# A change to a kernel

A Trainium2 kernel in raw Bass. Each change is traced through the code before it is run; then its result is given, and at the end why.

## The inputs

The reference program's inputs, by name, type and shape:

~~~text
L0_attn_x: float32 [4, 1024, 128]
L0_attn_W_in: float32 [128, 512]
L0_attn_conv_w: float32 [256, 4]
L0_attn_conv_b: float32 [256]
L0_attn_W_xproj: float32 [256, 40]
L0_attn_W_dt: float32 [8, 256]
L0_attn_b_dt: float32 [256]
L0_attn_A_log: float32 [256, 16]
L0_attn_D: float32 [256]
L0_attn_W_out: float32 [256, 128]
L0_ffn_wg: float32 [128, 8]
L0_ffn_w1: float32 [8, 128, 512]
L0_ffn_b1: float32 [8, 512]
L0_ffn_w2: float32 [8, 512, 128]
L0_ffn_b2: float32 [8, 128]
L1_attn_Wq: float32 [128, 128]
L1_attn_Wk: float32 [128, 128]
L1_attn_Wv: float32 [128, 128]
L1_attn_Wo: float32 [128, 128]
L1_attn_Wf1: float32 [128, 8]
L1_attn_Wf2: float32 [8, 128]
L1_attn_Wg1: float32 [128, 8]
L1_attn_Wg2: float32 [8, 128]
L1_attn_norm_weight: float32 [128]
L1_ffn_phi_w: float32 [2048, 128]
L1_ffn_phi_b: float32 [2048]
L1_ffn_expert_w: float32 [64, 128, 128]
L1_ffn_expert_b: float32 [64, 128]
~~~

## The kernel

This version passes the check below. Parts that the changes do not touch are left out, as marked.

~~~python
from contextlib import ExitStack
import numpy as np
import concourse.bass as bass
from concourse import mybir
F32 = mybir.dt.float32
BF16 = mybir.dt.bfloat16
U32 = mybir.dt.uint32
ALU = mybir.AluOpType
ACT = mybir.ActivationFunctionType
AX = mybir.AxisListType.X
P = 128
CHUNK = 512
EPS = 1e-5
LOWEST = -3.0e38
BATCH, TIME, D = 4, 1024, 128
TOKENS = BATCH * TIME
TILES = TOKENS // P
PER_BATCH = TIME // P
# ... lines 19 to 21 left out
E, K, H = 8, 2, 512
# ... lines 23 to 33 left out
NEXP, PSLOT = 64, 32
SOFT = NEXP * PSLOT
ST = SOFT // P
EPT = P // PSLOT
NH = NEXP // 2
UNITS = 2 * TILES
RING = 4
HW = SOFT // 2
# ... lines 42 to 50 left out
SP = 4
# ... lines 52 to 62 left out
def build(nc, a, out, disp, ytok, bvals, vrows, lrows):
    with ExitStack() as ctx:
        def sb(name, shape, dt=F32):
            return ctx.enter_context(nc.sbuf_tensor(name, shape, dt))
        sems = {}
        def sem(name):
            if name not in sems:
                sems[name] = ctx.enter_context(nc.semaphore(name))
            return sems[name]
# ... lines 72 to 77 left out
        X = sb("X", [P, TILES, D])
        XN = sb("XN", [P, TILES, ROW])
        XT = sb("XT", [P, BATCH, CONV_PAD + TIME])
        ps = ctx.enter_context(nc.psum_tensor("ps", [P, 8, CHUNK], F32))
        loads = [[], []]
        def resident(name, shape, src, dt=F32):
            t = sb("c_" + name, shape, dt)
            full = t[tuple(slice(None) for _ in shape)]
            loads[name not in ("ident", "rev", "wg", "row_id")].append((full, src))
            return t
        ident = resident("ident", [P, P], a["k_ident"])
# ... lines 89 to 92 left out
        b2 = resident("b2", [P, E, D], a["L0_ffn_b2"].partition_broadcast(P))
# ... lines 94 to 101 left out
        phiT = sb("c_phiT", [P, SOFT])
# ... lines 103 to 108 left out
        Wfg1 = resident("Wfg1", [P, P], a["h_Wfg1"])
        Wfg2 = resident("Wfg2", [P, 2, D], a["h_Wfg2"])
        norm_w = resident("norm_w", [P, 1], a["h_norm_w"])
# ... lines 112 to 117 stand in the diff
        eps = sb("eps", [P, 1])
        zero = sb("zero", [P, ROW])
        diag_D = sb("diag_D", [P, DT, P])
        W_bc3 = sb("W_bc3", [P, DT, LOW])
        one_row = sb("one_row", [P, LOW], BF16)
        A_neg = sb("A_neg", [P, DT, DS])
        stats = sb("stats", [P, TILES, 6])
        ln_s = sb("ln_s", [P, 9, TILES])
        stage = sb("stage", [P, HALVES, CHUNK])
        ARENA = 120 * 256
        arena = sb("arena", [P, ARENA])
        class Cut:
            def __init__(self):
                self.at = 0
            def __call__(self, shape, dt=F32):
                n = int(np.prod(shape))
# ... lines 134 to 146 left out
        cut = Cut()
        cut.at = ARENA - 6 * P
        setup_at = cut.at
        tri_f = cut([P])
# ... lines 151 to 156 stand in the diff
        dtile = cut([EC, PER_CHUNK, ROW])
        dT = stage
        hT = cut([EC, HB, CHUNK])
# ... lines 160 to 175 left out
        cut = Cut()
# ... lines 177 to 182 left out
        BCs = cut([TOKENS], BF16)
# ... lines 184 to 188 left out
        cut.at = 0
# ... lines 190 to 196 left out
        cut = Cut()
# ... lines 198 to 202 left out
        cut.at = NEXP * D + ST * D
# ... lines 204 to 216 left out
        vb.append(cut([TIME]))
# ... lines 218 to 220 left out
        cut = Cut()
        We = cut([NEXP, D])
        Lc = cut([RING, HW])
        mxC = [cut([TILES, PSLOT])]
        eb_at = cut.at
        eb = cut([ST, D])
        Ed = cut([RING, HW])
        Dd = cut([RING, HW])
# ... lines 229 to 233 left out
        mxC.append(cut([TILES, PSLOT]))
        cut.at = NEXP * D
        Yt = cut([ST, D])
        Lt = [cut([SOFT])]
        cut.at = eb_at
        Ec_last = cut([ST, P])
        Ec = [cut([ST, P]) for _ in range(RING - 1)] + [Ec_last]
        slotX = cut([SOFT])
# ... lines 242 to 247 stand in the diff
        part = [b2[:, j, :] for j in range(2)]
        lnz = b2[:, 2, :]
        Rz = [b2[:, 3 + j, :] for j in range(3)]
        def pbank(i, n=1):
            return ps[:, i, :] if n == 1 else ps[:, i:i + n, :].rearrange("p a b -> p (a b)")
# ... lines 253 to 259 left out
        def over(t, n):
            return t.unsqueeze(2).to_broadcast([t.shape[0], t.shape[1], n])
# ... lines 262 to 273 left out
        def stored_rows(s, u):
            return 16 * (2 + (UNITS // RING + 1) * s + u // RING + 1)
        def value_rows_stored(g):
            return 16 * (3 + (UNITS // RING if g < RING else 0))
        def loaded_rows(s, t):
            return 16 * (1 + SCANS // NB + (TILES + HD * BATCH) // NB * s + t // NB + 1)
# ... lines 280 to 312 left out
        def _(sp_):
            def tokens_in(b):
                sp_.dma_start(X[:, PER_BATCH * b:PER_BATCH * (b + 1), :],
                              a["L0_attn_x"][b].rearrange("(j p) d -> p j d", p=P)).then_inc(sem(f"row_in{b}"), 16)
            def clear_wide(t, name):
                n = 8 * t.shape[1]
                sp_.dma_start(t.rearrange("(p a c) d -> p a (c d)", p=P, c=8),
                              blank[:, 0:n].unsqueeze(1).to_broadcast([P, SLOTS // P // 8, n])).then_inc(sem(name), 16)
# ... lines 321 to 328 left out
            def clear(t, name):
                width = t.shape[1]
                sp_.dma_start(t.rearrange("(p a) d -> p a d", p=P),
                              zero[:, 0:width].unsqueeze(1).to_broadcast([P, SLOTS // P, width])).then_inc(sem(name), 16)
            for dst, src in loads[1]:
                sp_.dma_start(dst, src).then_inc(sem("consts1"), 16)
            def experts(m, k):
# ... lines 336 to 349 left out
                def rows(chunk, c, turned):
# ... lines 351 to 363 left out
                for c in range(EC):
                    rows(c, c, 0)
# ... lines 366 to 372 left out
                for g in range(TILES // GROUP):
                    sp_.dma_start(yg[:, GROUP * g:GROUP * (g + 1), :, :], yv[:, GROUP * g:GROUP * (g + 1), :, :])\
                        .then_inc(sem(f"got{g}"), 16)
# ... lines 376 to 386 left out
            for g in range(SCANS):
# ... lines 388 to 390 left out
                sp_.dma_start(Bs[:, g % NB, :], bvals[n, TIME * b:TIME * (b + 1)].partition_broadcast(P)).then_inc(sem(f"row_in{g % NB}"), 16)
            sp_.wait_ge(sem("scan_sum"), SCANS)
            sp_.dma_start(phiT[:, :], a["h_phi_wT"]).then_inc(sem("consts1"), 16)
            stage_end(sp_, 2)
            sp_.wait_ge(sem("phi_ps"), 4)
# ... lines 396 to 411 stand in the diff
                    if t >= len(Lt):
                        sp_.wait_ge(sem("LT"), 2 * (TILES * s + t - len(Lt) + 1))
                    elif q in (1, 2):
                        sp_.wait_ge(sem("xns"), TILES * s + TILES // 2 * q)
                    elif q == 3:
                        sp_.wait_ge(sem("Ed"), UNITS * (s + 1))
                        sp_.wait_ge(sem("Es"), UNITS * (s + 1))
                        sp_.wait_ge(sem("mD"), UNITS * (s + 1))
# ... lines 420 to 425 stand in the diff
                    half = slice(CHUNK * h, CHUNK * (h + 1))
                    sp_.wait_ge(sem("v_s"), 2 * b + h + 1)
                    sp_.dma_start(vrows[b][:, half], v_s[:, b % 2, half]).then_inc(sem(f"got{2 * b + h}"), 16)
                for h in range(HALVES):
                    sp_.wait_ge(sem(f"got{2 * b + h}"), value_rows_stored(2 * b + h))
                rows_by_v = vrows[b].rearrange("(h v) t -> v h t", v=HD)
                for v in range(HD):
# ... lines 433 to 435 left out
                    sp_.dma_start(vb[n % NB], rows_by_v[v].unsqueeze(1).to_broadcast([HEADS, HD, TIME]))\
                        .then_inc(sem(f"row_in{n % NB}"), 16)
# ... lines 438 to 453 left out
        def _(pool):
# ... lines 455 to 493 left out
            def step_size(v):
                b, h = v // 2, v % 2
                pool.wait_ge(sem("sp3"), v + 1)
                for d in range(DT):
                    part = slice(CHUNK * d, CHUNK * (d + 1))
                    pool.tensor_tensor(dlt[d][:, b * TIME + CHUNK * h:b * TIME + CHUNK * (h + 1)], sp_relu[:, v % SP, part],
                                       sp_ln[:, v % SP, part], ALU.add).then_inc(sem("delta"), 1)
            def input_term(g):
                b, d, n = unit(g)
                hold(pool, sem("dtu"), g // DS + 1)
                hold(pool, sem(f"row_in{g % NB}"), 16 * (g // NB + 2))
                if g >= NW:
                    hold(pool, sem("scan_sum"), g + 1 - NW)
                pool.tensor_tensor(w[g % NW], dtu[:, g // DS % 2, :], Bs[:, g % NB, :], ALU.mult).then_inc(sem("scan_in"), 1)
            def output_term(g):
                hold(pool, sem("scan"), g + 1)
                hold(pool, sem("Cs"), g // 2 + 1)
                pool.tensor_tensor(w[g % NW], w[g % NW], Cs[:, g // 2 % 2, :], ALU.mult).then_inc(sem("term_pool"), 1)
# ... lines 512 to 526 left out
            def soft(s, k, beside=None):
                base = UNITS * s
                def normalise(u, r):
                    hold(pool, sem("rD"), u + 1)
                    if not below(u, RING):
                        hold(pool, sem("slotX"), u + 1 - RING)
                    pool.tensor_tensor(Dd[:, r, :].rearrange("p (n q) -> p n q", q=PSLOT),
                                       Ed[:, r, :].rearrange("p (n q) -> p n q", q=PSLOT),
                                       over(rD[:, r, :], PSLOT), ALU.mult).then_inc(sem("Dd"), 1)
                def shift(u, r):
# ... lines 537 to 539 left out
                    pool.tensor_tensor(Ed[:, r, PSLOT * NA:].rearrange("p (n q) -> p n q", q=PSLOT),
                                       Lc[:, r, PSLOT * NA:].rearrange("p (n q) -> p n q", q=PSLOT),
                                       over(mD[:, r, NA:], PSLOT), ALU.add).then_inc(sem("Es"), 1)
# ... lines 543 to 546 left out
                        if beside and r == 1 and below(i, 1):
                            beside()
                        if not below(RING * i + r, 2):
                            normalise(u - 2, (r - 2) % RING)
# ... lines 551 to 562 stand in the diff
                pool.wait_ge(sem(f"row_in{n % NB}"), 16 * (SCANS // NB + 2 + (TILES + n) // NB))
                if v == 0:
                    pool.wait_ge(sem("kq"), 4 * b + 2)
                if n == IN_COMBINE:
# ... lines 567 to 569 left out
                pool.tensor_tensor(kv[n % NKV], k_s[:, b % 2, :], vb[n % NB], ALU.mult).then_inc(sem("scan_in"), 1)
            def query_term(n):
# ... lines 572 to 574 left out
                pool.tensor_tensor(kv[n % NKV], kv[n % NKV], q_s[:, n // HD % 2, :], ALU.mult).then_inc(sem("term_pool"), 1)
            def heads(y):
                for h in range(HALVES):
# ... lines 578 to 580 left out
                    pool.tensor_tensor(nrm[:, h, :], og[:, y % 2, CHUNK * h:CHUNK * (h + 1)], rms[:, h, :], ALU.mult)\
# ... lines 582 to 598 left out
        def _(act):
            chain = Chain(act, "act_chain")
# ... lines 601 to 617 left out
            def ln_copies(n, b, h, bank):
                c = 2 * b + h
                if n in KEPT:
                    hold(act, sem("ln_x"), 8 * n + c + 1)
                    act.activation(XN[:, ds(4 * c, 4), 0:D], stage[:, h, :].rearrange("p (j d) -> p j d", d=D),
                                   ACT.Copy).then_inc(sem("ln_keep"), 1)
                hold(act, sem("ln_T"), 8 * n + c + 1)
                rows = P - 1 if n == 3 else P
                act.activation(XT[0:rows, ds(b, 1), CONV_PAD + CHUNK * h:CONV_PAD + CHUNK * (h + 1)].rearrange("p a t -> p (a t)"),
                               pbank(bank)[0:rows, :], ACT.Copy).then_inc(sem("ln_XT"), 1)
# ... lines 628 to 640 left out
            def first_taps(v, h):
                for d in range(DT):
# ... lines 643 to 645 left out
                    act.activation(cacc[:, d, :], tap(d, h, 0), ACT.Copy, scale=conv_w[:, d, 0:1]).then_inc(sem(f"tap{d}"), 1)
            def experts(m, k):
# ... lines 648 to 654 left out
                if m == 0:
                    act.wait_ge(sem("consts1"), 16 * len(loads[1]))
# ... lines 657 to 663 left out
                def evac_T(v, c):
                    hold(act, sem("d_T"), v + 1)
                    act.activation(dT[:, c, :], pbank(c), ACT.Copy).then_inc(sem("dT"), 1)
# ... lines 667 to 716 left out
            def low_rank(v, b, h):
                hold(act, sem("bc_ps"), v + 1)
                act.activation(BCs[0:96, ds(b * TIME + CHUNK * h, CHUNK)], pbank(6 + h)[0:96, :], ACT.Copy).then_inc(sem("dts"), 1)
                if below(v, 1):
                    act.wait_ge(sem("ones"), 8)
                act.activation(dts[0:LOW - 96, ds(b, 1), CHUNK * h:CHUNK * (h + 1)].rearrange("p a t -> p (a t)"),
                               pbank(6 + h)[96:LOW, :], ACT.Copy).then_inc(sem("dts"), 1)
# ... lines 724 to 739 left out
            def output_gate(g):
# ... lines 741 to 745 left out
                act.activation(Cs[:, g // 2 % 2, :], pbank(0, 2), ACT.Copy).then_inc(sem("Cs"), 1)
# ... lines 747 to 763 left out
            def soft(s, k, beside=None, ahead=None):
                base = UNITS * s
                def copy_xt(t, r):
                    if not below(t, 2):
                        hold(act, sem("L"), base + 2 * t - 2)
                    act.activation(xts[:, r, :], XT[:, ds(t // PER_BATCH, 1), ds(CONV_PAD + (P * t) % TIME, P)]
                                   .rearrange("p a t -> p (a t)"), ACT.Copy).then_inc(sem("xts"), 1)
                def copy_xn(t, r):
                    if not below(t, 2):
                        hold(act, sem("slotX"), base + 2 * t - 2)
                    act.activation(xns[:, r, :], XN[:, ds(t, 1), 0:D].rearrange("p a d -> p (a d)"),
                                   ACT.Copy).then_inc(sem("xns"), 1)
                def copy_L(u, r):
                    hold(act, sem("L"), base + u + 1)
                    if not below(u, RING):
                        hold(act, sem("Es"), base + u + 1 - RING)
                        hold(act, sem("mD"), base + u + 1 - RING)
                        hold(act, sem(f"got{r}"), stored_rows(s, 0) - 16 + 16 // RING * (u - r))
                    act.activation(Lc[:, r, :], pbank(2 * (r % 2), 2), ACT.Copy).then_inc(sem("Lc"), 1)
                def units(i):
                    last = isinstance(i, int) and i == UNITS // RING - 1
                    for r in range(RING):
# ... lines 786 to 802 left out
                        act.activation(Ed[:, r, PSLOT * NA:], Ed[:, r, PSLOT * NA:], ACT.Exp).then_inc(sem("Ed"), 1)
# ... lines 804 to 818 left out
                def slots_root(h):
                    act.wait_ge(sem("slot_v"), 2 * s + h + 1)
                    chain(act.activation(slotB[:, 1024 * h:1024 * (h + 1)], pbank(4 + 2 * h, 2), ACT.Ln, bias=eps[:, :]))
# ... lines 822 to 830 left out
                def exp_T(t, p):
# ... lines 832 to 834 left out
                        act.wait_ge(sem("Yt"), 4 * (s + 1))
                    if p == 0 and t >= RING:
                        act.wait_ge(sem("Y"), v + 1 - RING)
                    act.activation(Ec[t % RING][:, 8 * p:8 * (p + 1), :].rearrange("p a b -> p (a b)"), pbank(2 * p, 2), ACT.Exp)\
                        .then_inc(sem("Ec"), 1)
                def inverse_sum(t):
                    v = first + t
                    act.wait_ge(sem("total"), v + 1)
                    act.activation(lnz, pbank(4)[:, 0:P], ACT.Ln).then_inc(sem("lnz"), 1)
                    act.wait_ge(sem("lnz"), v + 1)
# ... lines 845 to 850 stand in the diff
                exp_T(0, 1)
                slots_root(0)
                slots_root(1)
                exp_T(1, 0)
# ... lines 855 to 873 left out
                act.activation(Wo[:, :], Wo[:, :], ACT.Copy, scale=norm_w[:, 0:1]).then_inc(sem("Wo_w"), 1)
# ... lines 875 to 885 left out
            def value_rows(x):
                if x >= 2:
                    act.preload_act_table(ACT.Sigmoid)
                for h in range(HALVES):
                    act.wait_ge(sem("v_ps"), 2 * x + h + 1)
                    if x >= 2:
                        act.wait_ge(sem(f"got{2 * (x - 2) + h}"), value_rows_stored(2 * (x - 2) + h))
                    act.activation(v_s[:, x % 2, CHUNK * h:CHUNK * (h + 1)], gla_bank(x, "v", h), ACT.Copy).then_inc(sem("v_s"), 1)
            def low_rows(x):
                for h in range(HALVES):
                    act.wait_ge(sem("low_ps"), 2 * x + h + 1)
                    act.activation(low[:, h, :], gla_bank(x, "low", h), ACT.Copy).then_inc(sem("low"), 1)
# ... lines 898 to 918 left out
            def forget_bank(b):
# ... lines 920 to 924 left out
                act.activation(pbank(0, 2), f_s, ACT.Copy).then_inc(sem("f_bank"), 1)
            def query_bank(b):
# ... lines 927 to 929 left out
                act.activation(pbank(2, 2), q_s[:, b % 2, :], ACT.Copy).then_inc(sem("q_bank"), 1)
# ... lines 931 to 1017 left out
        def _(dve):
            chain = Chain(dve, "dve_chain")
# ... lines 1020 to 1031 left out
            def ln_shift(n, c):
                dve.wait_ge(sem("ln_rstd"), 8 * n + c + 1)
                dve.scalar_tensor_tensor(ln_s[:, 0, 4 * c:4 * (c + 1)], ln_s[:, 4, 4 * c:4 * (c + 1)], -1.0,
                                         ln_s[:, 7, 4 * c:4 * (c + 1)], ALU.mult, ALU.mult).then_inc(sem("ln_shift"), 1)
# ... lines 1036 to 1069 left out
            def locate(m, r, q=0):
# ... lines 1071 to 1091 left out
                dve.tensor_tensor(put_at[:, TILES * q + PER_CHUNK * c0:TILES * q + PER_CHUNK * c1], slot[:, q, ts], far[:, q, ts],
                                  ALU.add).then_inc(sem("slots"), 1)
            def number_rows():
                chain(dve.tensor_copy(XN[:, :, D], row_id[:, :]))
# ... lines 1096 to 1101 left out
            for c in range(CHUNKS):
                if c % 2 == 0:
                    dve.wait_ge(sem(f"row_in{c // 2}"), 16)
                ln_statistics(0, c)
                if c == 1:
                    dve.wait_ge(sem("consts0"), 16 * len(loads[0]))
                    chain(dve.tensor_scalar(tri[:, :], tri_f, -1.0, None, ALU.add))
# ... lines 1109 to 1118 left out
            def derive():
                dve.wait_ge(sem("consts1"), 16 * len(loads[1]))
                for d in range(DT):
                    dve.tensor_scalar(diag_D[:, d, :], ident[:, :], D_skip[:, d:d + 1], None, ALU.mult)
                dve.tensor_copy(W_bc3[:, :, 96:96 + RANK], W_x[:, :, 0:RANK])
                dve.memset(W_bc3[:, :, 96 + RANK:97 + RANK], 0.0)
                dve.tensor_copy(W_bc3[:, :, 97 + RANK:LOW], W_x[:, :, RANK:RANK + DS])
                chain(dve.memset(one_row[:, :], 0.0))
# ... lines 1127 to 1132 stand in the diff
                d21, e2, den, gt1, gt2 = g1[4], g1[5], g1[6], g1[7], g1[8]
                ok = g64[1].rearrange("p (a b) -> p a b", b=TILES)
                dve.tensor_tensor(d21, g1[1], g1[0], ALU.subtract).then_inc(sem("gates"), 1)
                chain(dve.tensor_scalar(ok, place, CAP + 0.5, None, ALU.is_lt))
                dve.wait_ge(sem("g_exp"), m + 1)
                chain(dve.tensor_scalar(den, e2, 1.0, None, ALU.add))
                chain(dve.reciprocal(gt1, den))
                chain(dve.tensor_tensor(gt2, e2, gt1, ALU.mult))
                for q, g in enumerate((gt1, gt2)):
                    chain(dve.scalar_tensor_tensor(gate[:, q, :], g, 0.5, ok[:, q, :], ALU.mult, ALU.mult))
# ... lines 1143 to 1145 left out
                for g in range(TILES // PUT):
                    dve.wait_ge(sem(f"put{g}"), 16 * PUT * (K * m + 1))
                    ids = XN[:, PUT * g:PUT * (g + 1), D]
                    dve.tensor_scalar(ids, ids, 1.0, None, ALU.add).then_inc(sem("second"), 1)
                sbase = 16 * m
                def places(v, r, loaded, used):
                    rows = dtile[:, r % 2, :, D]
# ... lines 1153 to 1155 left out
                    dve.tensor_scalar(empty[:, r, :], rows, 0.5, FAR, ALU.is_lt, ALU.mult).then_inc(sem("empty"), 1)
                    dve.wait_ge(sem("empty"), v + 1)
                    dve.scalar_tensor_tensor(y_at[:, PER_CHUNK * r:PER_CHUNK * (r + 1)], rows, -1.0, empty[:, r, :], ALU.add, ALU.add)\
                        .then_inc(sem("y_at"), 1)
                def add_bias(n, r, e):
                    dve.wait_ge(sem("l2"), done(m, n))
                    dve.tensor_tensor(yo[:, r, :, :], pbank(6 + r % 2).rearrange("p (j d) -> p j d", d=D),
                                      b2[:, ds(e, 1), :].to_broadcast([P, PER_CHUNK, D]), ALU.add).then_inc(sem("y_out"), 1)
# ... lines 1164 to 1168 left out
                def chunks(i, first, last=False):
                    for r in range(YR):
                        p, c = r // 2, r % 2
                        v = sbase + 4 * i + r
                        for hb in (1, 3):
                            dve.wait_ge(sem("l1"), HB * v + hb + 1)
                            dve.tensor_scalar(hT[:, c, hb, :], pbank(2 + hb),
                                              b1[:, ds(2 * i + p, 1), hb:hb + 1].rearrange("p a b -> p (a b)"), 0.0,
                                              ALU.add, ALU.max).then_inc(sem("hT_dve"), 1)
# ... lines 1178 to 1207 left out
            def split_bc(v, b, h):
# ... lines 1209 to 1212 left out
                dve.tensor_tensor(bcf[0:96, :], pbank(6 + h)[0:96, :], S[0:96, :], ALU.subtract).then_inc(sem("bc_rest"), 1)
# ... lines 1214 to 1217 left out
                dve.tensor_tensor(S[64:96, :], bcf[64:96, :], bcm[64:96, :], ALU.subtract).then_inc(sem("BCs"), 1)
            def project(b, first):
                for h in range(HALVES):
                    v = 2 * b + h
                    for j in range(1, DCONV):
                        for d in range(DT):
                            dve.wait_ge(sem(f"tap{d}"), 3 * v + j)
                            dve.scalar_tensor_tensor(cacc[:, d, :], tap(d, h, j), conv_w[:, d, j:j + 1], cacc[:, d, :],
                                                     ALU.mult, ALU.add).then_inc(sem(f"conv{d}" if j == DCONV - 1 else f"tap{d}"), 1)
# ... lines 1227 to 1229 left out
            def magnitude(v):
# ... lines 1231 to 1236 left out
                dve.scalar_tensor_tensor(sp_ln[:, v % SP, :], sp_relu[:, v % SP, :], -2.0, x, ALU.mult, ALU.add).then_inc(sem("sp1"), 1)
# ... lines 1238 to 1247 left out
            def spread_steps_times_u(q):
# ... lines 1249 to 1251 left out
                dve.tensor_tensor(dtu[:, q % 2, :], pbank(0, 2), uc[:, d, b, :], ALU.mult).then_inc(sem("dtu"), 1)
# ... lines 1253 to 1257 left out
            def output_term(g):
                dve.wait_ge(sem("scan"), g + 1)
                dve.wait_ge(sem("bc"), g + 2)
                dve.tensor_tensor(w[g % NW], w[g % NW], pbank(0, 2), ALU.mult).then_inc(sem("term_dve"), 1)
            def gated(q):
                b, d = q // DT, q % DT
                dve.wait_ge(sem("scan_sum"), DS * (q + 1))
                dve.tensor_tensor(uc[:, d, b, :], pbank(6, 2), zs[:, d, b, :], ALU.mult).then_inc(sem("yz"), 1)
# ... lines 1266 to 1299 left out
            def soft(s, k, beside=None):
                base = UNITS * s
                def maxima(u, t, r):
                    dve.wait_ge(sem("Lc"), u + 1)
                    if not below(u, RING):
                        dve.wait_ge(sem("Es"), u + 1 - RING)
                    dve.tensor_reduce(mD[:, r, :], Lc[:, r, :].rearrange("p (n q) -> p n q", q=PSLOT), AX, ALU.max, negate=True)\
                        .then_inc(sem("mD"), 1)
                    dve.tensor_reduce(mxC[r % 2][:, ds(t, 1), :].rearrange("p a q -> p (a q)"),
                                      pbank(2 * (r % 2), 2).rearrange("p (n q) -> p q n", q=PSLOT), AX, ALU.max)\
                        .then_inc(sem("mxC"), 1)
                def sums(u, r):
                    dve.wait_ge(sem("Ed"), u + 1)
                    dve.tensor_reduce(sD[:, r, NA:], Ed[:, r, PSLOT * NA:].rearrange("p (n q) -> p n q", q=PSLOT), AX, ALU.add)\
# ... lines 1314 to 1316 left out
                def units(i):
                    for r in range(RING):
                        u = base + RING * i + r
                        maxima(u, 2 * i + r // 2, r)
                        if not below(RING * i + r, 1):
                            sums(u - 1, (r - 1) % RING)
                        if beside and r == 1 and below(i, 1):
                            beside()
# ... lines 1325 to 1331 stand in the diff
                                      ALU.max, ALU.min).then_inc(sem("clipped"), 1)
                for h in range(2):
                    dve.wait_ge(sem("slot_m"), 2 * s + h + 1)
                    dve.tensor_tensor(slotA[:, 1024 * h:1024 * (h + 1)], slotX[:, 1024 * h:1024 * (h + 1)], pbank(4 + 2 * h, 2),
                                      ALU.subtract).then_inc(sem("slot_c"), 1)
                first = TILES * s
# ... lines 1338 to 1346 stand in the diff
                        .then_inc(sem("C"), 1)
                def residual(t0, t1):
                    dve.wait_ge(sem("Y"), first + t1)
                    xb = X[:, t0:t1, :]
                    at = t0 % PER_CHUNK
                    dve.scalar_tensor_tensor(xb, token_bank(s, t0)[:, P * at:P * (at + t1 - t0)].rearrange("p (j d) -> p j d", d=D), 0.5,
                                             xb, ALU.mult, ALU.add).then_inc(sem("s_add"), 1)
# ... lines 1354 to 1358 left out
                def slot_scale(h):
                    dve.wait_ge(sem("slot_r"), 2 * s + h + 1)
                    dve.tensor_tensor(slotA[:, 1024 * h:1024 * (h + 1)], slotA[:, 1024 * h:1024 * (h + 1)],
                                      slotB[:, 1024 * h:1024 * (h + 1)], ALU.mult).then_inc(sem("slot_n"), 1)
                tree(0)
                slot_scale(0)
                slot_scale(1)
                tree(1)
                weigh(0)
# ... lines 1368 to 1374 stand in the diff
                for t in range(FIRST, TILES):
                    weigh(t - 2)
                    c, step = (t - PER_CHUNK - LAG) // PER_CHUNK, (t - PER_CHUNK - LAG) % PER_CHUNK
# ... lines 1378 to 1381 left out
                    tree(t)
# ... lines 1383 to 1397 left out
            def silu_kq(x, j):
                t, c = ((k_s, 1.0), (q_s, float(HD) ** -0.5))[j]
                for h in range(HALVES):
                    dve.wait_ge(sem("kq_sig"), 4 * x + 2 * j + h + 1)
                    dve.scalar_tensor_tensor(t[:, x % 2, CHUNK * h:CHUNK * (h + 1)], gla_bank(x, "kq"[j], h), c, sg[:, h, :], ALU.mult, ALU.mult)\
# ... lines 1403 to 1410 left out
            def query_term(n):
                dve.wait_ge(sem("scan"), SCANS + n + 1)
                dve.wait_ge(sem("q_bank"), n // HD + 1)
                dve.tensor_tensor(kv[n % NKV], kv[n % NKV], pbank(2, 2), ALU.mult).then_inc(sem("term_dve"), 1)
            def gated(y):
                dve.wait_ge(sem("scan_sum"), SCANS + HD * (y + 1))
                dve.tensor_tensor(og[:, y % 2, :], g_s[:, y % 2, :], pbank(4, 2), ALU.mult).then_inc(sem("og"), 1)
            def attended(c):
                dve.wait_ge(sem("a_out"), c + 1)
                xb = X[:, 4 * c:4 * (c + 1), :]
                dve.tensor_tensor(xb, xb, pbank(6 + c % 2).rearrange("p (j d) -> p j d", d=D), ALU.add).then_inc(sem("a_add"), 1)
# ... lines 1422 to 1476 left out
        def _(pe):
            pe.wait_ge(sem("ones"), 7)
            pe.wait_ge(sem("consts0"), 16 * len(loads[0]))
# ... lines 1480 to 1534 left out
            def experts(m, k):
# ... lines 1536 to 1587 left out
                def weigh(g):
                    pe.wait_ge(sem(f"got{g}"), 16 * (m + 1))
# ... lines 1590 to 1675 left out
            def add(g):
# ... lines 1677 to 1729 left out
            pe.wait_ge(sem("consts1"), 16 * (len(loads[1]) + 1))
# ... lines 1731 to 1734 left out
            def soft(s, k, beside=None):
                base = UNITS * s
                pe.wait_ge(sem("consts1"), 16 * (len(loads[1]) + 2))
                pe.wait_ge(sem("x_one"), 16 * (s + 1))
                def logits(u, t, r):
# ... lines 1740 to 1742 left out
                    if not below(u, 2):
                        pe.wait_ge(sem("Lc"), u - 1)
                        pe.wait_ge(sem("mxC"), u - 1)
# ... lines 1746 to 1749 left out
                def gather(u, t, r, start, stop):
# ... lines 1751 to 1757 left out
                    ins.then_inc(sem("slotX"), 1)
# ... lines 1759 to 1770 left out
                for r in range(RING):
                    gather(base + UNITS - RING + r, TILES - 2 + r // 2, r, False, r >= 2)
                for h in range(2):
                    pe.wait_ge(sem("clipped"), 2 * s + h + 1)
                    for c in range(2):
                        at = 1024 * h + CHUNK * c
                        ins = pe.matmul(pbank(4 + 2 * h + c), mean_w[:, :], slotX[:, at:at + CHUNK], start=True, stop=True)
                    ins.then_inc(sem("slot_m"), 1)
                def slot_squares(h):
                    pe.wait_ge(sem("slot_sq"), 2 * s + h + 1)
                    for c in range(2):
                        at = 1024 * h + CHUNK * c
# ... lines 1783 to 1801 stand in the diff
                    pe.wait_ge(sem("tree"), v + 1)
                    if v:
                        pe.wait_ge(sem("Rz"), v)
                    if t == 0:
                        pe.wait_ge(sem("slot_r"), 2 * s + 1)
                    if t == 1:
                        pe.wait_ge(sem("Yt"), 4 * s + 1)
                    pe.matmul(pbank(4)[:, 0:P], same_p[:, :], part[t % 2], start=True, stop=True).then_inc(sem("total"), 1)
                def combine(t):
                    v, c, at = first + t, t // PER_CHUNK, t % PER_CHUNK
                    if t == 0:
                        pe.wait_ge(sem("Yt"), 4 * (s + 1))
# ... lines 1814 to 1817 left out
                    pe.wait_ge(sem("C"), v + 1)
                    for j in range(ST):
                        ins = pe.matmul(token_bank(s, t)[:, P * at:P * (at + 1)], Ec[t % RING][:, j, :], Yt[:, j, :],
                                        start=(j == 0), stop=(j == ST - 1))
# ... lines 1822 to 1828 stand in the diff
                        for t in range(4):
                            for j in range(EPT):
                                n = EPT * (4 * g + t) + j
                                ins = pe.matmul(pbank(4 + g)[PSLOT * j:PSLOT * (j + 1), P * t:P * (t + 1)],
# ... lines 1833 to 1838 stand in the diff
                turn_logits(1)
                total(0)
                slot_outputs()
                turn_logits(2)
# ... lines 1843 to 1867 left out
            def values(x, halves=range(HALVES)):
                for h in halves:
                    if x == 0:
                        pe.wait_ge(sem("Ec"), 2 * TILES - 1)
# ... lines 1872 to 1879 left out
            def low_rank(x):
                for h in range(HALVES):
                    if x:
                        pe.wait_ge(sem("v_s"), 2 * x + h + 1)
                    else:
                        pe.wait_ge(sem("Ec"), 2 * TILES)
# ... lines 1886 to 1999 left out
def constants():
    i = np.arange(P)
    f = np.float32
    hs = np.zeros((P, HD, P), f)
# ... lines 2004 to 2006 left out
    return {
        "k_ident": np.eye(P, dtype=f),
        "k_tri": (i[:, None] <= i[None, :]).astype(f),
# ... lines 2010 to 2015 stand in the diff
        "k_head_mean": (i[:, None] // HD == i[None, :] // HD).astype(f) / HD,
        "k_head_sum": hs,
    }
def kernel(**inputs):
    import concourse.bacc as bacc
    from concourse.bass_utils import run_bass_kernel_spmd
    arr = {k: np.ascontiguousarray(v) for k, v in inputs.items()}
    col = lambda v: np.ascontiguousarray(v.reshape(-1, P).T)
    arrays = {k: arr[k] for k in (
        "L0_attn_x", "L0_attn_W_in", "L0_attn_conv_w", "L0_attn_W_xproj", "L0_attn_A_log", "L0_attn_W_out", "L0_ffn_wg",
        "L0_ffn_w1", "L0_ffn_w2", "L0_ffn_b2", "L1_attn_Wq", "L1_attn_Wk", "L1_attn_Wv", "L1_attn_Wo", "L1_ffn_phi_b", "L1_ffn_expert_w", "L1_ffn_expert_b")}
    arrays["h_b1"] = np.ascontiguousarray(arr["L0_ffn_b1"].reshape(E, HB, P).transpose(2, 0, 1))
    arrays["h_Wfg1"] = np.zeros((P, P), arr["L1_attn_Wf1"].dtype)
    arrays["h_Wfg1"][:, :HD], arrays["h_Wfg1"][:, HD:2 * HD] = arr["L1_attn_Wf1"], arr["L1_attn_Wg1"]
    arrays["h_Wfg2"] = np.zeros((P, 2, D), arr["L1_attn_Wf2"].dtype)
    arrays["h_Wfg2"][:HD, 0], arrays["h_Wfg2"][HD:2 * HD, 1] = arr["L1_attn_Wf2"], arr["L1_attn_Wg2"]
    arrays["h_conv_b"] = col(arr["L0_attn_conv_b"])
    arrays["h_W_dt"] = np.zeros((P, DI), arr["L0_attn_W_dt"].dtype)
    arrays["h_W_dt"][:RANK], arrays["h_W_dt"][RANK] = arr["L0_attn_W_dt"], arr["L0_attn_b_dt"]
    arrays["h_D"] = col(arr["L0_attn_D"])
    arrays["h_phi_wT"] = np.ascontiguousarray(arr["L1_ffn_phi_w"].T)
# ... lines 2037 to 2045 left out
    ytok = [nc.dram_tensor(f"token_outputs{m}", (K * TOKENS, D), F32, kind="Internal").ap() for m in range(2)]
    bvals = nc.dram_tensor("input_gates", (DS, TOKENS), F32, kind="Internal").ap()
    vrows = nc.dram_tensor("value_rows", (BATCH, D, TIME), F32, kind="Internal").ap()
    lrows = nc.dram_tensor("logit_rows", (TOKENS, SOFT), F32, kind="Internal").ap()
# ... lines 2050 to 2052 left out
~~~

## The check

Each version is built for the chip and then run in the instruction-level simulator with its race detector on. The run must end, and the outputs must be finite and agree with the reference within bounds. A version can fail by a data race, a semaphore race, a deadlock, NaN or inf, wrong values, a read of memory that it has not written, or a refusal by the build. The simulator fills memory that was never written with NaN and refuses most reads of bytes that still belong to an earlier tile.

## Change 1, to the kernel above

~~~diff
--- before.py
+++ after.py
@@ -112,6 +112,8 @@
         head_mean = resident("head_mean", [P, P], a["k_head_mean"])
         tri = sb("tri", [P, P], BF16)
         row32 = sb("row32", [96, 32], BF16)
+        identb = sb("identb", [P, P], BF16)
+        half_rows_of = sb("half_rows_of", [P, 2, P], BF16)
         onesb = sb("onesb", [P, P], BF16)
         mean_w = sb("mean_w", [P, P])
         segs = sb("segs", [P, 44 * E])
@@ -151,6 +153,8 @@
         row32_f = cut([32])[0:96, :]
         loads[0].append((tri_f, a["k_tri"]))
         loads[1].append((row32_f, a["k_row32"]))
+        halves_f = cut([2, PSLOT])
+        loads[1].append((halves_f, a["k_row_halves"]))
         cut = Cut()
         w1s = cut([2, H])
         w2s = cut([2, HB, D])
@@ -242,6 +246,9 @@
         slotA = cut([SOFT])
         slotB = cut([SOFT])
         Lt.append(cut([SOFT]))
+        mCT = cut([TOKENS // 2], BF16)
+        mCs = b2[:, :, :].rearrange("p a b -> p (a b)").bitcast(BF16).rearrange("p (t h q) -> p t h q", h=2, q=2 * PSLOT)
+        sums8 = slotX[:, 0:8 * P].rearrange("p (a b) -> p a b", b=P)
         XN_flat = XN[:, :, :].rearrange("p a b -> p (a b)")
         half_rows = TILES // 2 * ROW
         Lt = [Lt[1], XN_flat[:, 0:SOFT], XN_flat[:, half_rows:half_rows + SOFT], Lt[0]]
@@ -396,16 +403,15 @@
             sp_.dma_start(phiT[P - 1:P, :], a["L1_ffn_phi_b"].rearrange("(a e) -> a e", a=1)).then_inc(sem("consts1"), 16)
             experts(1, 2)
             def soft(s):
-                sp_.dma_start(We, a["L1_ffn_expert_w"].rearrange("n d h -> d n h")).then_inc(sem("we"), 16)
                 ebs = a["L1_ffn_expert_b"].rearrange("(s j) h -> j s h", j=EPT)
-                for j in range(EPT):
-                    sp_.dma_start(eb[PSLOT * j:PSLOT * (j + 1), :, :], ebs[j].partition_broadcast(PSLOT))\
-                        .then_inc(sem("we"), 16)
-                for u in range(UNITS):
-                    sp_.wait_ge(sem("Lc"), UNITS * s + u + 1)
-                    sp_.dma_start(lrows[P * (u // 2):P * (u // 2 + 1), HW * (u % 2):HW * (u % 2 + 1)], Lc[:, u % RING, :])\
-                        .then_inc(sem(f"got{u % RING}"), 16)
-                for t in range(TILES):
+                def expert_weights(i):
+                    if i < ST:
+                        sp_.dma_start(We[:, EPT * i:EPT * (i + 1), :],
+                                      a["L1_ffn_expert_w"][EPT * i:EPT * (i + 1), :, :].rearrange("n d h -> d n h")).then_inc(sem("we"), 16)
+                    elif i < ST + EPT:
+                        j = i - ST
+                        sp_.dma_start(eb[PSLOT * j:PSLOT * (j + 1), :, :], ebs[j].partition_broadcast(PSLOT)).then_inc(sem("we"), 16)
+                def load_rows(t):
                     q = t % len(Lt)
                     for u in (2 * t, 2 * t + 1):
                         sp_.wait_ge(sem(f"got{u % RING}"), stored_rows(s, u))
@@ -420,6 +426,17 @@
                         for r in range(RING):
                             sp_.wait_ge(sem(f"got{r}"), stored_rows(s, UNITS - 1))
                     sp_.dma_start(Lt[q], lrows[P * t:P * (t + 1), :]).then_inc(sem(f"row_in{q}"), 16)
+                for u in range(UNITS):
+                    sp_.wait_ge(sem("Lc"), UNITS * s + u + 1)
+                    sp_.dma_start(lrows[P * (u // 2):P * (u // 2 + 1), HW * (u % 2):HW * (u % 2 + 1)], Lc[:, u % RING, :])\
+                        .then_inc(sem(f"got{u % RING}"), 16)
+                    if u % 3 == 2:
+                        expert_weights(u // 3)
+                    if u == UNITS // 2 + PER_BATCH:
+                        load_rows(0)
+                        load_rows(1)
+                for t in range(2, TILES):
+                    load_rows(t)
             soft(0)
             for b in range(BATCH):
                 for h in range(HALVES):
@@ -551,12 +568,6 @@
                 dispatch_loop(pool, units)
                 for r in (2, 3):
                     normalise(base + UNITS - RING + r, r)
-                pool.wait_ge(sem("mx"), s + 1)
-                for t in range(TILES):
-                    rows = Lt[t % len(Lt)].rearrange("p (n q) -> p n q", q=PSLOT)
-                    pool.wait_ge(sem(f"row_in{t % len(Lt)}"), loaded_rows(s, t))
-                    pool.tensor_tensor(rows, rows, mxC[0][:, t, :].unsqueeze(1).to_broadcast([P, NEXP, PSLOT]), ALU.subtract)\
-                        .then_inc(sem("Lm"), 1)
             soft(0, 3)
             def product(n):
                 b, v = n // HD, n % HD
@@ -845,6 +856,11 @@
                     if t >= len(Rz):
                         act.wait_ge(sem("C"), v + 1 - len(Rz))
                     act.activation(Rz[t % len(Rz)], lnz, ACT.Exp, scale=-1.0).then_inc(sem("Rz"), 1)
+                def copy_maxima(g):
+                    act.wait_ge(sem("mCT_ps"), 2 * s + g + 1)
+                    act.activation(mCT[:, 1024 * g:1024 * (g + 1)], pbank(2 + g).bitcast(BF16), ACT.Copy).then_inc(sem("mCT"), 1)
+                copy_maxima(0)
+                copy_maxima(1)
                 slot_square(0)
                 exp_T(0, 0)
                 slot_square(1)
@@ -1127,6 +1143,10 @@
                 dve.memset(one_row[:, 96 + RANK:97 + RANK], 1.0 / P)
                 for j in range(3):
                     dve.tensor_copy(W_bc3[:, :, 32 * j:32 * (j + 1)], W_x[:, :, RANK:RANK + 32])
+                for h in range(2):
+                    dve.tensor_copy(half_rows_of[:, h, :].rearrange("p (j q) -> p j q", q=PSLOT),
+                                    halves_f[:, h, :].unsqueeze(1).to_broadcast([P, EPT, PSLOT]))
+                dve.tensor_copy(identb[:, :], ident[:, :])
                 chain(dve.tensor_copy(row32[:, :], row32_f))
             dve.wait_ge(sem("ones"), 4)
             def experts(m, k):
@@ -1325,7 +1345,12 @@
                 dispatch_loop(dve, units)
                 sums(base + UNITS - 1, RING - 1)
                 dve.wait_ge(sem("mxC"), UNITS * (s + 1))
-                dve.tensor_tensor(mxC[0], mxC[0], mxC[1], ALU.max).then_inc(sem("mx"), 1)
+                chain(dve.tensor_tensor(mxC[0], mxC[0], mxC[1], ALU.max))
+                by_half = mxC[0].rearrange("p (h t) q -> p t h q", h=2)
+                chain(dve.tensor_scalar(mCs[:, :, :, 0:PSLOT], by_half, -1.0, None, ALU.mult))
+                for h in range(2):
+                    dve.scalar_tensor_tensor(mCs[:, :, h, PSLOT:2 * PSLOT], by_half[:, :, h, :], -1.0, mCs[:, :, h, 0:PSLOT],
+                                             ALU.mult, ALU.subtract).then_inc(sem("mCs"), 1)
                 dve.wait_ge(sem("slotX"), UNITS * (s + 1))
                 for h in range(2):
                     dve.tensor_scalar(slotX[:, HW * h:HW * (h + 1)], pbank(4 + 2 * h, 2), -33000.0, 65000.0,
@@ -1338,9 +1363,15 @@
                 def tree(t):
                     v = first + t
                     dve.wait_ge(sem("Ec"), 2 * (v + 1))
+                    if v:
+                        dve.wait_ge(sem("tree"), v)
+                    E = Ec[t % RING]
+                    chain(dve.tensor_tensor(sums8, E[:, 0:8, :], E[:, 8:16, :], ALU.add))
+                    chain(dve.tensor_tensor(sums8[:, 0:4, :], sums8[:, 0:4, :], sums8[:, 4:8, :], ALU.add))
+                    chain(dve.tensor_tensor(sums8[:, 0:2, :], sums8[:, 0:2, :], sums8[:, 2:4, :], ALU.add))
                     if t >= 2:
                         dve.wait_ge(sem("total"), v - 1)
-                    dve.tensor_reduce(part[t % 2], Ec[t % RING].rearrange("p a b -> p b a"), AX, ALU.add).then_inc(sem("tree"), 1)
+                    dve.tensor_tensor(part[t % 2], sums8[:, 0, :], sums8[:, 1, :], ALU.add).then_inc(sem("tree"), 1)
                 def weigh(t):
                     dve.wait_ge(sem("Rz"), first + t + 1)
                     dve.tensor_tensor(Ec[t % RING], Ec[t % RING], Rz[t % len(Rz)].unsqueeze(1).to_broadcast([P, ST, P]), ALU.mult)\
@@ -1368,7 +1399,7 @@
                 for g in range(4):
                     dve.wait_ge(sem("Yt_ps"), 4 * s + g + 1)
                     if g == 0:
-                        dve.wait_ge(sem("we"), 16 * (1 + EPT) * (s + 1))
+                        dve.wait_ge(sem("we"), 16 * (ST + EPT) * (s + 1))
                     dve.tensor_tensor(Yt[:, 4 * g:4 * (g + 1), :], pbank(4 + g).rearrange("p (s h) -> p s h", h=D),
                                       eb[:, 4 * g:4 * (g + 1), :], ALU.add).then_inc(sem("Yt"), 1)
                 tree(2)
@@ -1783,19 +1814,32 @@
                         ins = pe.matmul(pbank(4 + 2 * h + c), mean_w[:, :], slotB[:, at:at + CHUNK], start=True, stop=True)
                     ins.then_inc(sem("slot_v"), 1)
                 first = TILES * s
+                def turn_maxima():
+                    pe.wait_ge(sem("mCs"), 2 * (s + 1))
+                    pe.wait_ge(sem("Lc"), UNITS * (s + 1))
+                    for g in range(2):
+                        for j in range(8):
+                            ins = pe.transpose(pbank(2 + g).bitcast(BF16)[:, P * j:P * (j + 1)],
+                                               mCs[:, 8 * g + j, :, :].rearrange("p h q -> p (h q)"), identb[:, :])
+                        ins.then_inc(sem("mCT_ps"), 1)
                 def turn_logits(t):
                     v = first + t
-                    pe.wait_ge(sem("Lm"), v + 1)
+                    h, at_m = t // (TILES // 2), P * (t % (TILES // 2))
                     if t == 0:
-                        pe.wait_ge(sem("Lc"), UNITS * (s + 1))
-                        pe.wait_ge(sem("mxC"), UNITS * (s + 1))
+                        pe.wait_ge(sem("mCT"), 2 * (s + 1))
+                    maxima = mCT[:, at_m:at_m + P].unsqueeze(1).to_broadcast([P, 4, P])
                     for p in range(2):
                         if t:
                             pe.wait_ge(sem("Ec"), 2 * v + p - 1)
+                        for k in range(2):
+                            pe.matmul(pbank(2 * p + k), half_rows_of[:, h, :], maxima, start=True, stop=False)
+                        if p == 0:
+                            pe.wait_ge(sem(f"row_in{t % len(Lt)}"), loaded_rows(s, t))
                         for j in range(8):
                             at = 8 * p + j
-                            ins = pe.transpose(pbank(2 * p + j // 4)[:, P * (j % 4):P * (j % 4 + 1)],
-                                               Lt[t % len(Lt)][:, P * at:P * (at + 1)], ident[:, :])
+                            ins = pe.matmul(pbank(2 * p + j // 4)[:, P * (j % 4):P * (j % 4 + 1)],
+                                            Lt[t % len(Lt)][:, P * at:P * (at + 1)], ident[:, :],
+                                            start=False, stop=(j % 4 == 3), is_transpose=True)
                         ins.then_inc(sem("LT"), 1)
                 def total(t):
                     v = first + t
@@ -1822,7 +1866,7 @@
                     ins.then_inc(sem("Y"), 1)
                 def slot_outputs():
                     pe.wait_ge(sem("slot_r"), 2 * (s + 1))
-                    pe.wait_ge(sem("we"), 16 * (1 + EPT) * (s + 1))
+                    pe.wait_ge(sem("we"), 16 * (ST + EPT) * (s + 1))
                     pe.wait_ge(sem("lnz"), first + 1)
                     for g in range(4):
                         pe.wait_ge(sem("slot_t"), 2 * s + g // 2 + 1)
@@ -1833,6 +1877,7 @@
                                                 slotA[:, PSLOT * n:PSLOT * (n + 1)], We[:, n, :], start=True, stop=True,
                                                 skip_group_check=True)
                         ins.then_inc(sem("Yt_ps"), 1)
+                turn_maxima()
                 turn_logits(0)
                 slot_squares(0)
                 slot_squares(1)
@@ -2010,6 +2055,8 @@
         "k_row_id": (K * np.arange(TOKENS).reshape(P, TILES) + 1).astype(f),
         "k_rev": np.broadcast_to(np.arange(E, 0, -1).astype(f), (P, E)).copy(),
         "k_row32": (np.arange(96)[:, None] % 32 == np.arange(32)[None, :]).astype(f),
+        "k_row_halves": ((i[:, None, None] // 64 == np.arange(2)[None, :, None])
+                         & (i[:, None, None] % PSLOT == np.arange(PSLOT)[None, None, :])).astype(f),
         "k_center": (np.eye(P) - (i[:, None] == P - 1)).astype(f),
         "k_ones": np.ones((1, BATCH, TIME), f),
         "k_same_p": (i[:, None] % PSLOT == i[None, :] % PSLOT).astype(f),
~~~

### Trace

1. Hunks in order.
- SBUF: `identb`, `half_rows_of` (bf16).
- Setup arena: `halves_f` [2,32], one more entry in `loads[1]`.
- Soft arena: `mCT`; `mCs` aliases `b2`; `sums8` aliases `slotX`.
- SP: the `We` load splits into 16, `eb` stays 4, all interleaved with the row stores; `load_rows(0)` and `load_rows(1)` move to u == 40.
- Pool: the subtraction with its `mx` and `row_in` waits goes, and so does `Lm`.
- ACT: `copy_maxima` from banks 2 and 3.
- DVE `derive`: fills `half_rows_of` and `identb`.
- DVE `soft`: builds `mCs`; `tree` becomes pairwise adds; `we` total is 16*(ST+EPT).
- PE: `turn_maxima`; `turn_logits` seeds a bank with a bf16 matmul and adds transposes; `we` total likewise.
- Host: `k_row_halves`.

2. Does `mCT` fit? In words: `We` 8192, `Lc` 4096, `mxC[0]` 1024, so `eb_at` = 13312. From there `Ec_last` ends at 15360, three more `Ec` at 21504, `slotX` at 23552, `slotA` at 25600, `slotB` at 27648, the appended `Lt` at 29696. 2048 bf16 values are 1024 words, ending at 30720 = `ARENA`. It fits exactly. `setup_at` is 29952, so `mCT` covers the setup words, but those are consumed in `derive` or before it, long before. `halves_f` brings setup to 128+32+64 = 224 of 768 words.

3. Are the new constants written before use? `loads[1]` is appended before the SP emission loop and every count shown uses `len(loads[1])`. `derive` waits `consts1` before reading `halves_f`; `ident` came under `consts0`, already awaited by DVE. PE first uses `identb` after `mCs`, a later DVE increment. Ordered.

4. SP loop. `u % 3 == 2` occurs at u = 2, 5, ..., 62, so i = 0..20. i = 0..15 fill all 64 experts, i = 16..19 fill `eb`, i = 20 does nothing. 20 increments of 16 = 320 = 16*(16+4). `eb` occupies 13312 to 15360, apart from `Ed` and `Lc`. `Ec_last` shares it; exp at the fourth tile is preceded by the printed ACT wait `Yt` 4*(s+1). Its condition is left out, but that line is unchanged. No mismatch.

5. Can u = 40 deadlock? `load_rows(0)` needs the stores of u = 0, 1; `load_rows(1)` those of 2, 3 plus `xns` >= 16. Store 40 is already issued, so `copy_L(44)` may proceed; `copy_L(45)` would need store 41, which is blocked. `xns` 16 means tile 15, units 30 and 31, well behind unit 44: the rings are 4 deep. `copy_xn(15)` needs `slotX` 28. The SP wait therefore resolves.

6. Is the early load's destination free? `Lt[0]` is words 27648 to 29696, beyond `mxC[1]`: the omitted small buffers start at 23552 and `mxC[1]` follows them. `Lt[1]` is `XN_flat[:, 0:2048]`, within the first 16 rows, whose readers are counted by `xns` >= 16. The rows read from DRAM are covered by `got`. Each `got{r}` has one store in flight, because `copy_L` waits for the previous one. Stores still running touch other rows of `lrows`.

7. What did the removed Pool block protect? PE now waits `row_in` itself with `loaded_rows(s, t)`. Reloads wait `LT` >= 2*(t-3), incremented after both halves are transposed. Pool's first `product` waits `SCANS//NB`+2+8 units of 16, while tile 28 gives only +2+7, so Pool cannot run through on row loads. No printed wait on `Lm` or `mx` remains.

8. `mCs` aliases `part`, `lnz` and `Rz`. Could `tree(0)` overwrite it before PE reads? `tree(0)` waits `Ec` 2; exp follows the logits turn, which waits `mCT` 2, which follows `mCT_ps` 2, after all 16 transposes. `lnz` and `Rz` come later still, after `total`. Earlier `b2` readers are `add_bias` and `add_bias_by_tile` on DVE, which drains in `stage_end` before `soft(0, 3)`. Closed.

9. Indices. Row h*64 + part*32 + q of a transposed block is the hi or lo half for tile h*16 + t'. `half_rows_of[:, h]` adds both halves into output row j*32+q. t = 0: h 0, columns 0 to 127; t = 17: h 1, columns 128 to 255, block 1; t = 31: columns 1920 to 2047. `copy_maxima(1)` writes 1024 to 2047. Correct. The lo half is built after a `chain` on hi, and a bf16 pair rounding error is common to numerator and sum through `same_p`.

10. Banks. `turn_maxima` waits `Lc` 64 and `mCs`, which follows DVE's `mxC` 64, so banks 0 to 3 are idle. Eight 128-wide bf16 blocks are 2048 bytes, one bank; unit-step even runs that start on a 4-byte boundary land at their own addresses. ACT reads bank 2 only after its eight blocks, while PE writes bank 3. The seed at t = 0 waits `mCT` 2. At t = 1, p = 0, the wait is `Ec` 1; p = 1, `Ec` 2. No collision.

11. Does the transpose add to the seed? The Trainium skill's PSUM page says 1- and 2-byte transposes never accumulate, but `Lt` and `ident` are fp32, and it says an fp32 transpose does set the written bits; it does not state outright that an fp32 transpose adds. The seed has `start=True` over all 512 columns, and four `start=False` transposes follow in the same bank, none clearing it. If it overwrote instead, the unshifted exp would still be normalised unless it overflowed. `stop` comes on the last quarter; whether the group check accepts that cannot be decided here. The moving operand is [128,4,128] broadcast, 512 columns against a 512-column bank: sizes agree and both seed operands are bf16.

12. `tree`. `sums8` takes the first half of `slotX`. PE's reads ended before `slot_m`, awaited by DVE; DVE's own earlier read, under `slot_c`, ended before `Ec` 2, awaited by `tree(0)`, since ACT waits `slot_c` 2 before that exp. Each add into `sums8` is chained; the next call waits `tree` >= v. 8+8, 4+4, 2+2, 1+1 covers 16 blocks. `part` still waits `total`. `E` is local there.

13. ACT order: `copy_maxima` needs only PE's `turn_maxima`, which needs DVE's `mCs`, built before DVE waits `slotX`. PE issues `slot_m` ahead of it. No cycle.

14. No fault was found. The riskiest access is the fp32 transpose accumulating onto the seed, supported by `start=False` after the full-bank `start=True`; next is `mCs` over `part`, closed by the `mCT` wait. A pass is forecast, with an objection to the mixed group as the residual risk.

Verdict before the run: it passes the check (chance of passing: 77 in 100).

### Result

The version failed with a data race.

~~~text
RaceCondition: Single-core race (core 0)
WRITE(arena) without proper synchronization with prior op READ(arena) that updates got0 to 288, but this WRITE only waited on got0 >= 272. The prior op is SDMA packets on HWDGE queue of SP (qSPDynamicHW) engines 0,1,2,3,4,5,6,7,8,9,10,11,12,13,14,15 (#336 on engine 0).
Prior Instruction I-752 :  SP DMACopy wait:S[Lc]>=61 out=[dt.float32@logit_rows_set+7864320:[[2048, 128], [1, 1024]]] in=[dt.float32@arena_set+8192:[[30720, 128], [1, 1024]]] queue=qSPDynamicHW mode=Copy oob_is_err=True cce_op=AluOpType.bypass single_packet=False ant_dge_precooked=True  update:S[got0]+=16
Current Instruction I-9041 : DVE TensorTensor wait:S[we]>=320 out=[dt.float32@arena_set+8192:[[30720, 128], [1, 512]]] in=[dt.float32@ps_set+2048:[[4096, 128], [1, 512]], dt.float32@arena_set+13312:[[30720, 128], [1, 512]]] op=AluOpType.add  update:S[Yt]++1
~~~

## Trying a fix

The message sets SP's read of `Lc` slot 0 for unit 60 (I-752, `got0` to 288) against DVE's first `Yt` write at arena word 8192. `Yt` spans 8192 to 10240, thus slots 0 and 1. The 272 is `copy_L`'s wait before unit 60. Formerly every row load was queued behind all 64 stores, so on each ring its write followed their reads, and PE reached `Yt_ps` only through `Lm` and `row_in`. The change issues tiles 0 and 1 at `u == 40`, and the last `we` load at u = 59. Neither covers units 60 and 61. Tile 3's load waits for every store, but guards only slots 2 and 3. DVE needs `got0` and `got1` at 288 before `Yt`; waiting there keeps the early loads.

~~~diff
--- before.py
+++ after.py
@@ -1401,4 +1401,6 @@
                     if g == 0:
                         dve.wait_ge(sem("we"), 16 * (ST + EPT) * (s + 1))
+                        for r in range(2):
+                            dve.wait_ge(sem(f"got{r}"), stored_rows(s, UNITS - RING + r))
                     dve.tensor_tensor(Yt[:, 4 * g:4 * (g + 1), :], pbank(4 + g).rearrange("p (s h) -> p s h", h=D),
                                       eb[:, 4 * g:4 * (g + 1), :], ALU.add).then_inc(sem("Yt"), 1)
~~~

Both stores that read under `Yt` are now complete before its first write. They wait only on `Lc`, so no cycle arises. For s = 0 both counts are 16 * 18 = 288; later increments of `got0` and `got1` follow SP's own wait for all stores at tile 3. No space is added. The remaining risk is a fault hidden behind this one, chiefly the fp32 transposes adding to the seeded bank, or an alias in a left-out line. Chance of passing: 85 in 100.

The patched version passed the check.

The pass confirms that the two waits close the race and that the values hold; the patched version was not run on a chip. It cures the fault. It orders slightly more than the fault needs: slot 1 is first overwritten at `g == 2`, yet `got1` is awaited at `g == 0`. "They wait only on `Lc`" is false: SP must also pass the `got` and `xns` waits of `load_rows` at `u == 40`.

## Why change 1 failed

The deciding rule is the Trainium skill's DMA page: when a later descriptor on one engine's queue completes, earlier ones there have finished reading. Before the change, the completion of the first row loads therefore vouched for the stores' reads of `Lc`. `load_rows(2)` still follows the stores, but PE waits for it only in `turn_logits(2)`, after `slot_outputs()`. A chip has the same unordered read, so `Yt` values could reach `lrows`.

The trace in hindsight. Step 7 asked "What did the removed Pool block protect?" and answered only for the `Lt` rows and for Pool's own next waits. It assumed that PE's own `row_in` wait carried the same order, although the loads of tiles 0 and 1 behind that wait had moved ahead of stores 41 to 63.

Step 6 asked "Is the early load's destination free?" and never asked what the load's completion had vouched for. Step 2 added up the arena without placing `Yt`, yet `cut.at = NEXP * D` and `Lc`'s place after `We` are printed. Step 4 counted `we` to 320 correctly, but did not see that its last DMA precedes store 60. Comparing `Yt`'s range with `Lc` and listing DVE's waits before the first `Yt` write would have shown the gap.

Step 14's "No fault was found" falls with the gaps in steps 2, 4, 6 and 7. The three risks it named, the fp32 transpose onto the seed, `mCs` over `part` and the objection to the mixed group, did not make the patched version fail. The pass alone does not show that the transpose adds, since by step 11 an overwritten seed could still give values within the bounds.

To carry over. When a DMA is moved earlier in its queue, list every buffer reuse that relied on its completion to show that DMAs formerly ahead of it had finished reading, and find the wait that now covers each one.
